# A change to a kernel

A Trainium2 kernel in raw Bass. Each change is traced through the code before it is run; then its result is given, and at the end why.

## The inputs

From the reference program:

~~~python
kernel_name = 'mk_xattn_seq_d4_seqx_r8_2e4dce'
~~~

The reference program's inputs, by name, type and shape:

~~~text
x: float32 [4, 256, 256]
ctx_2048: float32 [4, 256, 256]
mask_BxS2_bf1: bool [4, 256]
L0_xattn_ln1_w: float32 [256]
L0_xattn_ln1_b: float32 [256]
L0_xattn_ln2_w: float32 [256]
L0_xattn_ln2_b: float32 [256]
L0_xattn_maa_x: float32 [256]
L0_xattn_maa_w1: float32 [256, 160]
L0_xattn_maa_w2: float32 [5, 32, 256]
L0_xattn_maa_stack: float32 [5, 256]
L0_xattn_time_decay: float32 [256]
L0_xattn_decay_w1: float32 [256, 64]
L0_xattn_decay_w2: float32 [64, 256]
L0_xattn_faaaa: float32 [32, 8]
L0_xattn_Wr: float32 [256, 256]
L0_xattn_Wk: float32 [256, 256]
L0_xattn_Wv: float32 [256, 256]
L0_xattn_Wg: float32 [256, 256]
L0_xattn_Wo: float32 [256, 256]
L0_xattn_gn_w: float32 [256]
L0_xattn_gn_b: float32 [256]
L0_xattn_ffn_maa_k: float32 [256]
L0_xattn_ffn_maa_r: float32 [256]
L0_xattn_ffn_Wk: float32 [256, 256]
L0_xattn_ffn_Wr: float32 [256, 256]
L0_xattn_ffn_Wv: float32 [256, 256]
L1_xattn_Wq: float32 [256, 256]
L1_xattn_Wk: float32 [256, 256]
L1_xattn_Wv: float32 [256, 256]
L1_xattn_Wo: float32 [256, 256]
L1_xattn_ln_gamma: float32 [256]
L1_xattn_ln_beta: float32 [256]
L1_xattn_gate: float32 [1]
L2_xattn_ln1_w: float32 [256]
L2_xattn_ln1_b: float32 [256]
L2_xattn_ln2_w: float32 [256]
L2_xattn_ln2_b: float32 [256]
L2_xattn_maa_x: float32 [256]
L2_xattn_maa_w1: float32 [256, 160]
L2_xattn_maa_w2: float32 [5, 32, 256]
L2_xattn_maa_stack: float32 [5, 256]
L2_xattn_time_decay: float32 [256]
L2_xattn_decay_w1: float32 [256, 64]
L2_xattn_decay_w2: float32 [64, 256]
L2_xattn_faaaa: float32 [32, 8]
L2_xattn_Wr: float32 [256, 256]
L2_xattn_Wk: float32 [256, 256]
L2_xattn_Wv: float32 [256, 256]
L2_xattn_Wg: float32 [256, 256]
L2_xattn_Wo: float32 [256, 256]
L2_xattn_gn_w: float32 [256]
L2_xattn_gn_b: float32 [256]
L2_xattn_ffn_maa_k: float32 [256]
L2_xattn_ffn_maa_r: float32 [256]
L2_xattn_ffn_Wk: float32 [256, 256]
L2_xattn_ffn_Wr: float32 [256, 256]
L2_xattn_ffn_Wv: float32 [256, 256]
L3_xattn_ln1_scale: float32 [256]
L3_xattn_ln1_offset: float32 [256]
L3_xattn_wq1: float32 [256, 2048]
L3_xattn_bq1: float32 [2048]
L3_xattn_wk1: float32 [256, 2048]
L3_xattn_bk1: float32 [2048]
L3_xattn_wv1: float32 [256, 2048]
L3_xattn_bv1: float32 [2048]
L3_xattn_wo1: float32 [2048, 256]
L3_xattn_bo1: float32 [256]
L3_xattn_bias_k1: float32 [1, 1, 16, 128]
L3_xattn_bias_v1: float32 [1, 1, 16, 128]
L3_xattn_ln2_scale: float32 [256]
L3_xattn_ln2_offset: float32 [256]
L3_xattn_wq2: float32 [256, 2048]
L3_xattn_bq2: float32 [2048]
L3_xattn_wk2: float32 [256, 2048]
L3_xattn_bk2: float32 [2048]
L3_xattn_wv2: float32 [256, 2048]
L3_xattn_bv2: float32 [2048]
L3_xattn_wo2: float32 [2048, 256]
L3_xattn_bo2: float32 [256]
L3_xattn_bias_k2: float32 [1, 1, 16, 128]
L3_xattn_bias_v2: float32 [1, 1, 16, 128]
L3_xattn_ln_mlp_scale: float32 [256]
L3_xattn_ln_mlp_offset: float32 [256]
L3_xattn_w_fc1: float32 [256, 1024]
L3_xattn_b_fc1: float32 [1024]
L3_xattn_w_fc2: float32 [1024, 256]
L3_xattn_b_fc2: float32 [256]
~~~

## The kernel

This version passes the check below. Parts that the changes do not touch are left out, as marked.

~~~python
from contextlib import ExitStack
import concourse.bass as bass
from concourse import mybir
F32 = mybir.dt.float32
F32R = mybir.dt.float32r
U8 = mybir.dt.uint8
ALU = mybir.AluOpType
ACT = mybir.ActivationFunctionType
AX_X = mybir.AxisListType.X
P = 128
B, T, E = 4, 256, 256
NTOK = B * T
C = E // P
TILES = NTOK // P
HALF = 512
# ... lines 16 to 18 left out
HPC = P // D1
H3, D3 = 16, 128
KEYS = T + 2
F3 = 1024
FT = F3 // P
# ... lines 24 to 27 left out
UCOL = 30
NV = UCOL + S
G1, B1, GATE, LN3, BFC1 = 0, 2, 4, 5, 17
BQ, BK, BIASK = (BFC1 + FT + 32 * i for i in range(3))
HMASK = BIASK + 32
NVA = HMASK + HPC
# ... lines 34 to 36 left out
def build_program(nc, x_in, ctx_in, mask_in, prev_in, s0_in, const_in, wrk_in, vec_in, veca_in,
                  w1l_in, w3_in, wv_in, rows_in, bv_in, biasv_in, fc1_in, fc2_in, out):
    with ExitStack() as stack:
        def sem(name):
            return stack.enter_context(nc.semaphore(name))
        def sb(name, shape, dt=F32, where=stack):
            return where.enter_context(nc.sbuf_tensor(name, shape, dt))
        X = sb("X", [P, TILES, E])
# ... lines 45 to 49 left out
        CONST = sb("CONST", [P, 3, P])
        IDENT, CENTER, MEAN8 = CONST[:, 0, :], CONST[:, 1, :], CONST[:, 2, :]
        EPSC = sb("EPSC", [P, 1])
        VEC = sb("VEC", [P, 2, NV])
        VECA = sb("VECA", [P, NVA])
# ... lines 55 to 61 left out
        W1L = sb("W1L", [P, 4, C, E])
# ... lines 63 to 87 left out
        with ExitStack() as scope:
            HF = sb("HF", [P, C, NTOK], F32, scope)
            Hh = sb("Hh", [P, C, NTOK], F32R, scope)
# ... lines 91 to 95 left out
            WOh = sb("WOh", [P, 2, E], F32R, scope)
            WOl = sb("WOl", [P, 2, E], F32R, scope)
# ... lines 98 to 115 left out
            NS3 = sb("NS3", [P, 2, 2], F32, scope)
            RS3 = sb("RS3", [P, 2, 2], F32, scope)
# ... lines 118 to 126 stand in the diff
        FC1 = W1L[:, :, :, :].rearrange("p w c e -> p (w c e)").rearrange("p (c f) -> p c f", c=C)
        FC2 = KV1[:, 0, :].rearrange("p (f e) -> p f e", f=FT)
# ... lines 129 to 152 left out
        banks = [stack.enter_context(nc.psum_tensor(f"bank{i}", [P, 512], F32)) for i in range(8)]
# ... lines 154 to 157 left out
        turned = sem("turned")
        x_sum = sem("x_sum")
# ... lines 160 to 174 left out
        xkr_ready, fk_ready, fk_pos, fk_sq, fr_ready, fr_th, fv_ready, fv_mul = (
# ... lines 176 to 184 left out
        ld_wo, ld_aux, ld_bo, ld_fc1, ld_fc2, ld_bfc2 = (
            sem(n) for n in ("ld_wo", "ld_aux", "ld_bo", "ld_fc1", "ld_fc2", "ld_bfc2"))
        hb_ready = sem("hb_ready")
        h_rows, h_hi, h_lo, wqk_hi, wqk_lo, wo_hi, wo_lo, wv_hi, wv_lo, key_hi, key_lo = (
            sem(n) for n in ("h_rows", "h_hi", "h_lo", "wqk_hi", "wqk_lo", "wo_hi", "wo_lo", "wv_hi", "wv_lo",
                             "key_hi", "key_lo"))
        qk_full, qk_hi, qk_lo, v_full, v_added, v_hi, v_lo, o_full, o_added = (
            sem(n) for n in ("qk_full", "qk_hi", "qk_lo", "v_full", "v_added", "v_hi", "v_lo", "o_full",
                             "o_added"))
        s3_ready, s3_max, s3_shift, p3_ready, p3_inv, p3_scaled, p3_bias, p3_turned, pt3_hi, pt3_lo = (
            sem(n) for n in ("s3_ready", "s3_max", "s3_shift", "p3_ready", "p3_inv", "p3_scaled", "p3_bias",
                             "p3_turned", "pt3_hi", "pt3_lo"))
        c3_ready, c3_hi, c3_lo = sem("c3_ready"), sem("c3_hi"), sem("c3_lo")
        pb_clear, pb_one, aux_ready, waux_out, pb_turned, pbt_out, aux_rows = (
            sem(n) for n in ("pb_clear", "pb_one", "aux_ready", "waux_out", "pb_turned", "pbt_out", "aux_rows"))
        hm_ready, fc1_ready, gelu_out, fc2_ready = (
            sem(n) for n in ("hm_ready", "fc1_ready", "gelu_out", "fc2_ready"))
        stored = sem("stored")
        block = stack.enter_context(nc.Block())
        def lnw(li, col, c):
            return VEC[:, li, col + c:col + c + 1]
        def ln_moments(dve, n, src, pairs):
            tiles = [2 * pair + k for pair in pairs for k in range(2)]
            for m in tiles:
                nc.vector.bn_stats(STAT[:, m, :], src[:, m, :]).then_inc(ln_stats, 1)
            for m in tiles:
                dve.wait_ge(ln_stats, TILES * n + m + 1)
                nc.vector.bn_aggr(MV[:, m, :], STAT[:, m, :]).then_inc(ln_mv, 1)
        def ln_normalise(dve, n, src, pairs, dst=None):
            dst = XNT if dst is None else dst
            for pair in pairs:
                t = slice(2 * pair, 2 * pair + 2)
                dve.wait_ge(ln_root, 4 * n + pair + 1)
                nc.vector.reciprocal(VE[:, t], VL[:, t]).then_inc(ln_inv, 1)
            for pair in pairs:
                dve.wait_ge(ln_inv, 4 * n + pair + 1)
                for m in (2 * pair, 2 * pair + 1):
                    nc.vector.tensor_scalar(dst[:, m, :], src[:, m, :], MV[:, m, 0:1], VE[:, m:m + 1],
                                            ALU.subtract, ALU.mult).then_inc(ln_rows, 1)
# ... lines 224 to 226 left out
        def ln_pair(dve, n, pair, x_count):
            dve.wait_ge(x_sum, x_count)
            ln_dve(dve, n, X, [pair])
        def ln_act(act, n, pairs=(0, 1, 2, 3)):
            for pair in pairs:
                t = slice(2 * pair, 2 * pair + 2)
                act.wait_ge(ln_mv, TILES * n + 2 * pair + 2)
                nc.scalar.activation(VL[:, t], MV[:, t, 1], ACT.Sqrt, bias=EPSC[:, 0:1]).then_inc(ln_root, 1)
        def turn(pe, src, c, hf, where):
            for k in range(4):
# ... lines 237 to 257 stand in the diff
        def earlier(line):
            step = {"qk": 8, "v": 4, "o": 8}
            return [(k, n - step[k]) for k, n in line]
        def products(case, s):
            if case == "prologue":
                at, before, line = 0, [None] * 4, PROLOGUE
# ... lines 264 to 270 stand in the diff
                line, todo = flat(case), slots(case)[s]
                k = sum(len(y) for y in slots(case)[:s])
                return [(*x, PRODUCT_BANKS[(at + k + m) % 4], (before + line)[k + m]) for m, x in enumerate(todo)]
            return [(*x, PRODUCT_BANKS[(at + m) % 4], (before + line)[m]) for m, x in enumerate(todo)]
# ... lines 275 to 281 stand in the diff
                else:
                    eng.wait_ge(o_added, 8 * I + n + 1)
        def attention_pairs(eng, a, pair):
            pair(8 * a, "first")
            with eng.Fori(8 * a + 1, 8 * a + 7) as i:
# ... lines 287 to 291 left out
        def _(sp):
# ... lines 293 to 298 left out
            sp.dma_start(W1L[:, :, :, :], w1l_in).then_inc(ld_w1l, 16)
# ... lines 300 to 305 left out
                            sp.dma_start(dst[p0:p0 + 16, :, :], src[:, 4 * c + b, :]).then_inc(moved[name], 16)
            def rwkv_moves(li):
# ... lines 308 to 313 stand in the diff
                        p0 = 32 * b + 16 * c
                        sp.dma_start(ATT[:, 4 * c + b, :], AS[p0:p0 + 16, :, :]).then_inc(moved[f"a{b // 2}"], 16)
            rwkv_moves(0)
# ... lines 317 to 322 stand in the diff
                             ).then_inc(ld_wqk, 16)
            def load_wo(H):
                sp.dma_start(WO3[:, :], w3_in[bass.ds(H, 1), :, 2, :].rearrange("o p e -> p (o e)")).then_inc(ld_wo3, 16)
            def load_wv(I):
                sp.dma_start(WV3[:, :, :], wv_in[bass.ds(I, 1), :, :, :].rearrange("o p c e -> p (o c) e")
# ... lines 328 to 336 stand in the diff
                sp.wait_ge(wo_lo, 2 * I + 1)
                load_wo(2 * I + 1)
                sp.wait_ge(v_added, 4 * I + 4)
                load_bv(I + 1)
                sp.wait_ge(wv_lo, I + 2)
                load_wv(I + 2)
                sp.wait_ge(wqk_lo, 2 * I + 4)
                load_qk(2 * I + 4)
                sp.wait_ge(wo_lo, 2 * I + 2)
                load_wo(2 * I + 2)
            sp.wait_ge(x_sum, 20)
# ... lines 348 to 351 left out
            sp.wait_ge(wqk_lo, 1)
# ... lines 353 to 368 stand in the diff
            sp.wait_ge(wo_lo, 29)
# ... lines 370 to 372 left out
            sp.wait_ge(wo_lo, 30)
# ... lines 374 to 383 stand in the diff
        @block.tensor
        def _(pe):
            def proj(bank, w, col, rhs, hf, m=0, stride=E):
                for c in range(C):
                    last = nc.tensor.matmul(banks[bank][:, :], w[:, col + stride * c + P * m:col + stride * c + P * m + P],
# ... lines 389 to 404 left out
            def context_rows():
                pe.wait_ge(ln_rows, 2 * TILES)
                for c, hf in TURN_ORDER:
                    turn(pe, XNC, c, hf, LOW)
            def audio_keys(q):
# ... lines 410 to 412 left out
                proj(4 + q, W1L[:, 1, :, :].rearrange("p c e -> p (c e)"), 0, AT, q % 2, q // 2).then_inc(k1_proj, 1)
# ... lines 414 to 419 stand in the diff
                ln_turn(pe, lns[0], where)
# ... lines 421 to 423 left out
                for i, q in enumerate(QUARTERS):
# ... lines 425 to 454 left out
                for q in QUARTERS:
                    c, hf = q // 2, q % 2
                    nc.tensor.matmul(banks[4 + q][:, :], WRK[:, DW2 + P * c:DW2 + P * c + P],
                                     DT[:, hf * HALF:(hf + 1) * HALF], start=True, stop=True).then_inc(proj_ready, 1)
                project(1, WK)
                mix(3)
                project(2, WV)
# ... lines 462 to 467 stand in the diff
                        if q == 0:
                            pe.wait_ge(g_ready, 4)
                        audio_keys(q)
                for n, k in enumerate((0, 1, 2, 3, 4, 5, "bonus", 6, 7)):
# ... lines 472 to 474 left out
                    else:
# ... lines 476 to 481 stand in the diff
                    if k == 1:
# ... lines 483 to 490 left out
                if li == 0:
                    pe.wait_ge(coef_ready, 1)
# ... lines 493 to 502 stand in the diff
                    c, hf = q // 2, q % 2
# ... lines 504 to 587 left out
            rwkv(0, (0, 2), LOW)
            audio()
            rwkv(1, (3, 4), HIGH)
            def three(out_, lh, ll, rh, rl, first, last):
# ... lines 592 to 600 stand in the diff
                    for c in range(C):
                        cs, ts = slice(c * D3, (c + 1) * D3), slice(hf * HALF, (hf + 1) * HALF)
                        last = three(banks[bank][:, :], WQKh[:, pr, w, cs], WQKl[:, pr, w, cs], rh[:, c, ts],
                                     rl[:, c, ts], c == 0, c == C - 1)
                    last.then_inc(qk_full, 1)
                elif kind == "v":
                    pe.wait_ge(wv_lo, I + n // 4 + 1)
                    for k in range(2):
                        for c in range(C):
                            ts = slice((2 * (n % 4) + k) * P, (2 * (n % 4) + k + 1) * P)
                            last = three(banks[bank][:, k * 2 * D3:(k + 1) * 2 * D3], CTh[:, c, ts], CTl[:, c, ts],
                                         WVh[:, c, :], WVl[:, c, :], c == 0, c == C - 1)
                    last.then_inc(v_full, 1)
                else:
# ... lines 615 to 628 stand in the diff
                        pe.wait_ge(p3_ready, 2 * G - 1 + tt)
                    ts = slice((2 * b + tt) * P, (2 * b + tt + 1) * P)
                    three(banks[tt][:, 0:KEYS], Q3h[:, par, ts], Q3l[:, par, ts], K3h[:, par, b, :],
                          K3l[:, par, b, :], True, True).then_inc(s3_ready, 1)
            def turn3(I, s):
                G = 8 * I + s
                pe.wait_ge(p3_scaled, 2 * G + 2)
                if not (isinstance(G, int) and G < 1):
                    pe.wait_ge(pt3_lo, G)
# ... lines 638 to 642 left out
            def values3(I, s):
                G, b, ds_ = 8 * I + s, s % 4, slice((s // 4 % 2) * D3, (s // 4 % 2 + 1) * D3)
                pe.wait_ge(pt3_lo, G + 1)
                pe.wait_ge(v_lo, 4 * I + (b + 1 if s >= 0 else b - 3))
                if not (isinstance(G, int) and G < 1):
                    pe.wait_ge(c3_lo, G)
                for ss in range(2):
                    m = 2 * b + ss
                    last = three(banks[4][:, 0:T], V3h[:, m, ds_], V3l[:, m, ds_],
                                 PT3h[:, s % 2, ss, :], PT3l[:, s % 2, ss, :], ss == 0, ss == 1)
                last.then_inc(c3_ready, 1)
# ... lines 654 to 660 stand in the diff
                    if lagged(case, s, 1):
                        turn3(I, s - 1)
                    for x in proj_[1:]:
                        product(I, *x)
# ... lines 665 to 713 stand in the diff
                for f in range(FT):
# ... lines 715 to 732 left out
        def _(act):
# ... lines 734 to 737 left out
            def context_rows():
                for i, (c, hf) in enumerate(TURN_ORDER):
                    act.wait_ge(turned, 8 + i + 1)
                    nc.scalar.activation(AT[:, 4 * c + 2 * hf:4 * c + 2 * hf + 2, :],
                                         banks[2 * c + hf][:, :].rearrange("p (b t) -> p b t", b=2), ACT.Identity,
                                         scale=VECA[:, G1 + c:G1 + c + 1],
                                         bias=VECA[:, B1 + c:B1 + c + 1]).then_inc(at_ready, 1)
# ... lines 745 to 751 left out
            def shifted_rows(li, n_ln, n_turn, w, b, prev, where):
# ... lines 753 to 756 left out
                for i, (c, hf) in enumerate(TURN_ORDER):
                    if i == 2 and n_ln:
                        ln_act(act, n_ln, (3,))
                    act.wait_ge(turned, 4 * n_turn + i + 1)
                    nc.scalar.activation(XN[:, 4 * c + 2 * hf:4 * c + 2 * hf + 2, 1:T + 1],
                                         banks[where[2 * c + hf]][:, :].rearrange("p (b t) -> p b t", b=2),
                                         ACT.Identity, scale=lnw(li, w, c), bias=lnw(li, b, c)).then_inc(xn_ready, 1)
            def take(q, dst, func=ACT.Copy, sem_=None, **kw):
# ... lines 765 to 770 stand in the diff
                    context()
                    ln_act(act, 1)
                for i, q in enumerate(QUARTERS):
# ... lines 774 to 803 left out
                for k in range(S):
                    nc.scalar.activation(RK[:, k, :], RS[:, k, :], ACT.Copy,
                                         scale=VEC[:, li, UCOL + k:UCOL + k + 1]).then_inc(coef_ru, 1)
# ... lines 807 to 812 stand in the diff
                    if k == 3:
                        act.wait_ge(coef_sum, li + 1)
                        nc.scalar.copy(CF[:, :], banks[4][:, 0:T]).then_inc(coef_ready, 1)
                for q in range(2):
                    act.wait_ge(summed, 9 * (li + 1))
                    nc.scalar.copy(AS[:, 2 * q:2 * q + 2, :],
                                   banks[q][:, :].rearrange("p (b t) -> p b t", b=2)).then_inc(att_out, 1)
# ... lines 820 to 825 stand in the diff
                    take(q, SQ, ACT.Square).then_inc(squared, 1)
                for i, q in enumerate(QUARTERS):
                    c, hf = q // 2, q % 2
                    v = slice(4 * c + 2 * hf, 4 * c + 2 * hf + 2)
                    act.wait_ge(gvar, 4 * li + i + 1)
                    nc.scalar.activation(SD[:, v, :], banks[q][:, :].rearrange("p (b t) -> p b t", b=2), ACT.Ln,
                                         bias=EPSC[:, 0:1]).then_inc(glog, 1)
# ... lines 833 to 843 left out
                for pair in range(4):
                    act.wait_ge(fr_ready, 4 * li + pair + 1)
                    nc.scalar.activation(RR[:, 2 * pair:2 * pair + 2, :],
                                         banks[pair][:, :].rearrange("p (b t) -> p b t", b=2), ACT.Tanh,
                                         scale=0.5).then_inc(fr_th, 1)
# ... lines 849 to 899 left out
            def wv_high(I):
                act.wait_ge(ld_wv, 16 * (I + 1))
                nc.scalar.copy(WVh[:, :, :], WV3[:, :, :]).then_inc(wv_hi, 1)
            def key_bias(H, par):
                act.wait_ge(hb_ready, H + 1)
                nc.scalar.copy(K3h[:, par, :, T:KEYS],
                               HB[:, par, 2:3].unsqueeze(2).to_broadcast([P, B, 2])).then_inc(key_hi, 1)
            def take_high(I, kind, n, bank, before):
# ... lines 908 to 914 stand in the diff
                    else:
# ... lines 916 to 921 stand in the diff
                    nc.scalar.copy(V3h[:, m:m + 2, :], V3[:, n % 2, :, :]).then_inc(v_hi, 1)
            def turned_high(I, s):
                act.wait_ge(p3_turned, 8 * I + s + 1)
                nc.scalar.copy(PT3h[:, s % 2, :, :],
                               banks[2][:, :].rearrange("p (s t) -> p s t", s=2)).then_inc(pt3_hi, 1)
            def weights3(I, s):
# ... lines 928 to 932 left out
                for tt in range(2):
                    nc.scalar.activation(P3[:, s % 2, tt, 0:T + 1], banks[tt][:, 0:T + 1], ACT.Exp,
                                         scale=D3 ** -0.5, bias=NS3[:, s % 2, tt:tt + 1],
                                         accum_out=RS3[:, s % 2, tt:tt + 1]).then_inc(p3_ready, 1)
            def context_high(I, s):
                act.wait_ge(c3_ready, 8 * I + s + 1)
                nc.scalar.copy(C3h[:, (s // 4) % 2, (s % 4) * T:(s % 4 + 1) * T], banks[4][:, 0:T]).then_inc(c3_hi, 1)
# ... lines 940 to 946 stand in the diff
                    if lagged(case, s, 1):
# ... lines 948 to 953 stand in the diff
                        qk_high(2 * I + 2, 0)
# ... lines 955 to 961 left out
                        key_bias(2 * I + 2, 0)
# ... lines 963 to 1000 stand in the diff
                hf, f = n // FT, n % FT
                act.wait_ge(fc1_ready, n + 1)
                nc.scalar.activation(G3[:, f, hf * HALF:(hf + 1) * HALF], banks[4 + n % 4][:, :], ACT.Gelu,
                                     bias=VECA[:, BFC1 + f:BFC1 + f + 1]).then_inc(gelu_out, 1)
        @block.vector
        def _(dve):
# ... lines 1007 to 1138 left out
            def audio():
# ... lines 1140 to 1163 left out
                def body(i, c, c_next, last=False):
                    for j in range(8):
# ... lines 1166 to 1181 left out
                        if b and not (last and j > 4):
                            h, par, c_ = 2 * i + j // 4 + 1, (j // 4 + 1) % 2, c if j < 4 else c_next
# ... lines 1184 to 1204 left out
                for pair in range(4):
                    dve.wait_ge(out1_ready, pair + 1)
                    nc.vector.scalar_tensor_tensor(X[:, 2 * pair:2 * pair + 2, :],
                                                   banks[pair][:, :].rearrange("p (m d) -> p m d", m=2),
                                                   GT[:, 0:1], X[:, 2 * pair:2 * pair + 2, :], ALU.mult,
                                                   ALU.add).then_inc(x_sum, 1)
# ... lines 1211 to 1213 left out
            audio()
            rwkv(1, 4, 12, next_ln=5)
# ... lines 1216 to 1222 stand in the diff
                                                       HB[:, pr, 0:1],
                                                       Q3h[:, pr, v].bitcast(F32), ALU.add,
                                                       ALU.subtract).then_inc(qk_lo, 1)
                    else:
                        v = slice(2 * hf, 2 * hf + 2)
                        nc.vector.scalar_tensor_tensor(K3l[:, pr, v, 0:T],
                                                       banks[bank][:, :].rearrange("p (b t) -> p b t", b=2),
                                                       HB[:, pr, 1:2],
                                                       K3h[:, pr, v, 0:T].bitcast(F32), ALU.add,
                                                       ALU.subtract).then_inc(qk_lo, 1)
                elif kind == "v":
                    dve.wait_ge(v_full, 4 * I + n + 1)
                    dve.wait_ge(ld_bv, 16 * (I + n // 4 + 1))
                    if not (isinstance(I, int) and 4 * I + n < 2):
                        dve.wait_ge(v_lo, 4 * I + n - 1)
                    nc.vector.tensor_tensor(V3[:, n % 2, :, :],
                                            banks[bank][:, :].rearrange("p (m d) -> p m d", m=2),
                                            BV[:, :].unsqueeze(1).to_broadcast([P, 2, 2 * D3]),
                                            ALU.add).then_inc(v_added, 1)
                else:
                    v = slice(2 * (n % 4), 2 * (n % 4) + 2)
                    dve.wait_ge(o_full, 8 * I + n + 1)
                    nc.vector.tensor_tensor(X[:, v, :], banks[bank][:, :].rearrange("p (m d) -> p m d", m=2),
                                            X[:, v, :], ALU.add).then_inc(o_added, 1)
# ... lines 1247 to 1268 left out
            def context_low(I, s):
                pr, v = (s // 4) % 2, slice((s % 4) * T, (s % 4 + 1) * T)
# ... lines 1271 to 1276 left out
            def key_bias_low(H, par):
                dve.wait_ge(key_hi, H + 1)
                nc.vector.tensor_tensor(K3l[:, par, :, T:KEYS],
                                        HB[:, par, 2:3].unsqueeze(2).to_broadcast([P, B, 2]),
                                        K3h[:, par, :, T:KEYS].bitcast(F32), ALU.subtract).then_inc(key_lo, 1)
            for a in range(2):
# ... lines 1283 to 1289 stand in the diff
                        if lagged(case, s, 4):
                            n = s - 4
                            if s:
                                take_low(I, *[x for x in products(case, s - 1) if x[0] == "o"][0])
# ... lines 1294 to 1314 left out
                        if s == 4 and not final:
                            dve.wait_ge(qk_lo, 8 * I + 8)
                            dve.wait_ge(key_lo, 2 * I + 2)
                            head_biases(2 * I + 3, 1)
# ... lines 1319 to 1362 stand in the diff
            def rwkv(li):
                for n in range(5):
                    for i, q in enumerate(QUARTERS):
# ... lines 1366 to 1368 left out
                        nc.gpsimd.tensor_tensor(X5[n % 3][:, v, :], X5[n % 3][:, v, :], XN[:, v, 1:T + 1],
                                                ALU.add).then_inc(x5_ready, 1)
# ... lines 1371 to 1385 left out
            def audio():
# ... lines 1387 to 1389 left out
                def scale(i, j):
# ... lines 1391 to 1514 left out
~~~

## The check

Each version is built for the chip and then run in the instruction-level simulator with its race detector on. The run must end, and the outputs must be finite and agree with the reference within bounds. A version can fail by a data race, a semaphore race, a deadlock, NaN or inf, wrong values, a read of memory that it has not written, or a refusal by the build. The simulator fills memory that was never written with NaN and refuses most reads of bytes that still belong to an earlier tile.

## Change 1, to the kernel above

~~~diff
--- before.py
+++ after.py
@@ -118,9 +118,10 @@
             RI3 = sb("RI3", [P, 2, 2], F32, scope)
             PB = sb("PB", [P, TILES, 32], F32, scope)
             PBT = sb("PBT", [32, NTOK], F32, scope)
-            BVD = sb("BVD", [P, H3, 32], F32, scope)
-            WAUX = sb("WAUX", [32, E], F32, scope)
         WOALL = KV1[:, :, :].rearrange("p k (h e) -> p (k h) e", e=E)
+        AUX = W1L[:, :, :, :].rearrange("p w c e -> p (w c e)")
+        BVD = AUX[:, 0:H3 * 32].rearrange("p (h k) -> p h k", h=H3)
+        WAUX = [AUX[0:32, H3 * 32 + E * a:H3 * 32 + E * (a + 1)] for a in range(2)]
         with ExitStack() as scope:
             HM3 = sb("HM3", [P, C, NTOK], F32, scope)
             G3 = sb("G3", [P, FT, NTOK], F32, scope)
@@ -237,21 +238,23 @@
                 last = nc.tensor.transpose(banks[where[2 * c + hf]][:, k * P:(k + 1) * P],
                                            src[:, 4 * hf + k, c * P:(c + 1) * P], IDENT)
             last.then_inc(turned, 1)
-        def ln_turn(pe, n, where):
-            for hf in range(2):
+        def ln_turn(pe, n, where, halves=(0, 1)):
+            for hf in halves:
                 pe.wait_ge(ln_rows, TILES * n + 4 * hf + 4)
                 for c in range(C):
                     turn(pe, XNT, c, hf, where)
-        LOW, HIGH, MIXED = (0, 1, 2, 3), (4, 5, 6, 7), (2, 3, 6, 7)
+        LOW, HIGH, SPARE = (0, 1, 2, 3), (4, 5, 6, 7), (0, 1, 2, 4)
         TURN_ORDER = [(c, hf) for hf in range(2) for c in range(C)]
         def g_par(j):
             return j % 2
         PRODUCT_BANKS = (3, 5, 6, 7)
         PROJ = [[("v", 1), ("qk", 4)], [("v", 2), ("qk", 5)], [("v", 3), ("qk", 6)], [("qk", 7)], [("qk", 8)],
                 [("qk", 9)], [("qk", 10)], [("v", 4), ("qk", 11)]]
-        PROLOGUE = [("qk", 0), ("qk", 1), ("v", 0), ("qk", 2), ("qk", 3)]
+        PROLOGUE = [("qk", 1), ("qk", 3), ("v", 0), ("qk", 0), ("qk", 2)]
+        PLACE = {1: 0, 3: 1, 0: 2, 2: 3}
         def slots(case):
             return [[x for x in PROJ[s] if case != "last" or s < 4]
+                    + ([("pb", s - 6)] if case == "last" and s >= 6 else [])
                     + ([("o", s - 3)] if case != "first" or s >= 3 else []) for s in range(8)]
         def flat(case):
             return [x for y in slots(case) for x in y]
@@ -264,7 +267,7 @@
                 todo = PROLOGUE
             elif case == "end":
                 at, before = len(PROLOGUE + flat("first") + flat("last")), flat("last")[-4:]
-                line = todo = [("o", 5), ("o", 6), ("o", 7)]
+                line = todo = [("pb", 2), ("o", 5), ("pb", 3), ("o", 6), ("o", 7)]
             else:
                 at = len(PROLOGUE) + (0 if case == "first" else len(flat("first")))
                 before = PROLOGUE[-4:] if case == "first" else earlier(flat("steady")[-4:])
@@ -275,7 +278,9 @@
         def wait_taken(eng, I, product):
             if product is not None:
                 kind, n = product
-                if kind == "qk":
+                if kind == "pb":
+                    eng.wait_ge(pbt_out, 4 * (I // 8) + n + 1)
+                elif kind == "qk":
                     eng.wait_ge(qk_lo, 8 * I + n + 1)
                 elif kind == "v":
                     eng.wait_ge(v_added, 4 * I + n + 1)
@@ -308,6 +313,10 @@
                 to_scan(WT, WS, "w", decay_e, 4 * li)
                 for n, (src, dst, name) in enumerate(((KT, KS, "k"), (VT, VS, "v"), (RT, RS, "r"))):
                     to_scan(src, dst, name, proj_out, 18 * li + 6 + 4 * n)
+                if li == 1:
+                    sp.wait_ge(aux_ready, 1)
+                    load_aux(1)
+                    load_output_bias(0)
                 sp.wait_ge(att_out, 4 * (li + 1))
                 for b in range(B):
                     for c in range(C):
@@ -317,6 +326,14 @@
             sp.wait_ge(x_sum, 8)
             sp.dma_start(MU8[:, :], mask_in.to_broadcast([P, B * T])).then_inc(ld_mask, 16)
             sp.dma_start(WRK[:, :], wrk_in[1]).then_inc(ld_wrk, 16)
+            def load_aux(a):
+                sp.dma_start(WOALL, w3_in[H3 * a:H3 * (a + 1), :, 2, :].rearrange("h p e -> p h e")).then_inc(ld_wo, 16)
+                sp.dma_start(BVD, biasv_in[a]).then_inc(ld_aux, 16)
+            def load_output_bias(a):
+                sp.wait_ge(waux_out, a + 1)
+                sp.dma_start(WAUX[a][H3:H3 + 1, :], rows_in[a:a + 1, :]).then_inc(ld_bo, 16)
+            sp.wait_ge(x_sum, 12)
+            load_aux(0)
             rwkv_moves(1)
             def load_qk(H):
                 sp.dma_start(WQK[:, :, :], w3_in[bass.ds(H, 1), :, 0:2, :].rearrange("o p w e -> p (o w) e")
@@ -328,9 +345,6 @@
                              ).then_inc(ld_wv, 16)
             def load_bv(I):
                 sp.dma_start(BV[:, :], bv_in[bass.ds(I, 1), :].to_broadcast([P, 2 * D3])).then_inc(ld_bv, 16)
-            def load_aux(a):
-                sp.dma_start(WOALL, w3_in[H3 * a:H3 * (a + 1), :, 2, :].rearrange("h p e -> p h e")).then_inc(ld_wo, 16)
-                sp.dma_start(BVD[:, :, :], biasv_in[a]).then_inc(ld_aux, 16)
             def pair_loads(I):
                 sp.wait_ge(wqk_lo, 2 * I + 3)
                 load_qk(2 * I + 3)
@@ -353,16 +367,12 @@
             load_qk(1)
             sp.wait_ge(wv_lo, 1)
             load_wv(1)
-            load_aux(0)
-            sp.dma_start(FC1, fc1_in).then_inc(ld_fc1, 16)
+            load_output_bias(1)
+            sp.dma_start(FC2, fc2_in).then_inc(ld_fc2, 16)
             sp.dma_start(BFC2[:, :], rows_in[2:3, :].to_broadcast([P, E])).then_inc(ld_bfc2, 16)
             sp.wait_ge(wqk_lo, 2)
             load_qk(2)
-            with sp.Fori(0, 8) as i:
-                pair_loads(i)
-            sp.wait_ge(x_sum, 24)
-            load_aux(1)
-            with sp.Fori(8, 14) as i:
+            with sp.Fori(0, 14) as i:
                 pair_loads(i)
             sp.wait_ge(wqk_lo, 31)
             load_qk(31)
@@ -374,10 +384,10 @@
             load_wo(30)
             sp.wait_ge(wo_lo, 31)
             load_wo(31)
-            sp.wait_ge(aux_ready, 2)
-            sp.dma_start(FC2, fc2_in).then_inc(ld_fc2, 16)
+            sp.wait_ge(o_full, 128)
+            sp.dma_start(FC1, fc1_in).then_inc(ld_fc1, 16)
             for pair in range(4):
-                sp.wait_ge(x_sum, 30 + pair)
+                sp.wait_ge(x_sum, 22 + pair)
                 sp.dma_start(out.rearrange("b (h p) d -> p (b h) d", p=P)[:, 2 * pair:2 * pair + 2, :],
                              X[:, 2 * pair:2 * pair + 2, :]).then_inc(stored, 16)
             sp.wait_ge(stored, 64)
@@ -414,6 +424,13 @@
             def audio_values(pair):
                 pe.wait_ge(k1_out, pair + 1)
                 rows(4 + pair, W1L[:, 2, :, :].rearrange("p c e -> p (c e)"), AT, pair).then_inc(v1_proj, 1)
+            def bias_products(a, bank):
+                pe.wait_ge(ld_wo, 16 * (a + 1))
+                pe.wait_ge(ld_aux, 16 * (a + 1))
+                for h in range(H3):
+                    last = nc.tensor.matmul(banks[bank][0:32, 0:E], BVD[:, h, :], WOALL[:, h, :], start=(h == 0),
+                                            stop=(h == H3 - 1))
+                last.then_inc(aux_ready, 1)
             def rwkv(li, lns, where):
                 if li == 0:
                     pe.wait_ge(ld_small, 80)
@@ -462,6 +479,8 @@
                 mix(4)
                 project(3, WR)
                 project(4, WG)
+                if li == 1:
+                    bias_products(0, 3)
                 if li == 0:
                     context_rows()
                     for q in range(4):
@@ -476,6 +495,8 @@
                         pe.wait_ge(read_out, 8 * li + k + 1)
                         src = MK[k % 2]
                     for q in range(4):
+                        if li == 1 and n == 0 and q == 3:
+                            pe.wait_ge(waux_out, 1)
                         last = nc.tensor.matmul(banks[q][:, :], IDENT, src[:, 2 * q:2 * q + 2, :],
                                                 start=(n == 0), stop=(n == 8), skip_group_check=True)
                     last.then_inc(summed, 1)
@@ -493,10 +514,14 @@
                     for pair in range(4):
                         audio_values(pair)
                     pe.wait_ge(v1_ready, 4)
+                if li == 1:
+                    bias_products(1, 7)
                 for q in QUARTERS:
                     c, hf = q // 2, q % 2
                     if c == 0:
                         pe.wait_ge(moved[f"a{hf}"], 64 * (li + 1))
+                    if q == 3 and li == 1:
+                        pe.wait_ge(waux_out, 2)
                     nc.tensor.matmul(banks[4 + q][:, :], CENTER, ATT[:, 4 * c + 2 * hf:4 * c + 2 * hf + 2, :],
                                      start=True, stop=True).then_inc(centered, 1)
                 for i, q in enumerate(QUARTERS):
@@ -592,9 +617,14 @@
                 nc.tensor.matmul(out_, lh, rh, start=first, stop=False)
                 nc.tensor.matmul(out_, lh, rl, start=False, stop=False)
                 return nc.tensor.matmul(out_, ll, rh, start=False, stop=last)
-            def product(I, kind, n, bank, before):
+            def product(I, kind, n, bank, before, prologue=False):
                 wait_taken(pe, I, before)
-                if kind == "qk":
+                if kind == "pb":
+                    pe.wait_ge(p3_bias, 8 * I + 5 + n)
+                    for k in range(2):
+                        last = nc.tensor.transpose(banks[bank][0:32, k * P:(k + 1) * P], PB[:, 2 * n + k, :], IDENT)
+                    last.then_inc(pb_turned, 1)
+                elif kind == "qk":
                     pr, hf, w = (n // 4) % 2, (n // 2) % 2, n % 2
                     pe.wait_ge(wqk_lo, 2 * I + n // 4 + 1)
                     rh, rl = ((Hh, Hl), (CTh, CTl))[w]
@@ -615,14 +645,23 @@
                     pr = (n // 4) % 2
                     pe.wait_ge(c3_lo, 8 * I + n + 1)
                     pe.wait_ge(wo_lo, 2 * I + n // 4 + 1)
+                    a = I // 8 if isinstance(I, int) else 0
+                    ends = isinstance(I, int) and I % 8 == 7 and n >= 4
+                    if ends:
+                        pe.wait_ge(pbt_out, 4 * a + n - 3)
+                        pe.wait_ge(ld_bo, 16 * (a + 1))
                     for tt in range(2):
                         ts = slice((2 * (n % 4) + tt) * P, (2 * (n % 4) + tt + 1) * P)
                         last = three(banks[bank][:, tt * E:(tt + 1) * E], C3h[:, pr, ts], C3l[:, pr, ts],
-                                     WOh[:, pr, :], WOl[:, pr, :], True, True)
+                                     WOh[:, pr, :], WOl[:, pr, :], True, not ends)
+                        if ends:
+                            last = nc.tensor.matmul(banks[bank][:, tt * E:(tt + 1) * E], PBT[0:32, ts], WAUX[a],
+                                                    start=False, stop=True)
                     last.then_inc(o_full, 1)
             def scores3(I, s):
                 par, b, G = s // 4, s % 4, 8 * I + s
-                pe.wait_ge(qk_lo, 8 * I + 4 * par + 2 * (b // 2) + 2)
+                first = isinstance(I, int) and I % 8 == 0 and par == 0
+                pe.wait_ge(qk_lo, 8 * I + 4 * par + (b // 2 + 3 if first else 2 * (b // 2) + 2))
                 pe.wait_ge(key_lo, 2 * I + par + 1)
                 for tt in range(2):
                     if not (isinstance(G, int) and G < 1):
@@ -654,7 +693,7 @@
             def pair(I, case):
                 for s in range(8):
                     todo = products(case, s)
-                    proj_ = [x for x in todo if x[0] != "o"]
+                    proj_ = [x for x in todo if x[0] in ("qk", "v")]
                     scores3(I, s)
                     if proj_:
                         product(I, *proj_[0])
@@ -665,49 +704,33 @@
                     if lagged(case, s, 2):
                         values3(I, s - 2)
                     for x in todo:
-                        if x[0] == "o":
+                        if x[0] in ("pb", "o"):
                             product(I, *x)
-            def bias_products(a):
-                pe.wait_ge(p3_ready, 128 * (a + 1))
-                pe.wait_ge(ld_wo, 16 * (a + 1))
-                pe.wait_ge(ld_aux, 16 * (a + 1))
-                for h in range(H3):
-                    last = nc.tensor.matmul(banks[0][0:32, 0:E], BVD[:, h, :], WOALL[:, h, :], start=(h == 0),
-                                            stop=(h == H3 - 1))
-                last.then_inc(aux_ready, 1)
-            def bias_rows(a):
-                pe.wait_ge(p3_bias, 64 * (a + 1))
-                pe.wait_ge(pt3_lo, 64 * (a + 1))
-                for m in range(TILES):
-                    last = nc.tensor.transpose(banks[2 + m // 4][0:32, (m % 4) * P:(m % 4 + 1) * P], PB[:, m, :], IDENT)
-                    if m % 4 == 3:
-                        last.then_inc(pb_turned, 1)
-                pe.wait_ge(pbt_out, 2 * (a + 1))
-                pe.wait_ge(ld_bo, 16 * (a + 1))
-                pe.wait_ge(c3_lo, 64 * (a + 1))
-                for pair in range(4):
-                    for k in range(2):
-                        m = 2 * pair + k
-                        last = nc.tensor.matmul(banks[(0, 1, 4, 5)[pair]][:, k * E:(k + 1) * E],
-                                                PBT[0:32, m * P:(m + 1) * P], WAUX[0:32, :], start=True, stop=True)
-                    last.then_inc(aux_rows, 1)
             for a in range(2):
-                pe.wait_ge(fr_th, 8)
-                ln_turn(pe, 5 + a, MIXED if a else LOW)
-                pe.wait_ge(h_lo, 4 * (a + 1))
-                for x in products("prologue", 0):
+                first = products("prologue", 0)
+                ln_turn(pe, 5 + a, SPARE, [0])
+                if a:
+                    pe.wait_ge(o_added, 64)
+                else:
+                    pe.wait_ge(x_sum, 20)
+                for x in first[0:2]:
+                    product(8 * a, *x)
+                ln_turn(pe, 5 + a, SPARE, [1])
+                product(8 * a, *first[2])
+                for hf, x in enumerate(first[3:]):
+                    pe.wait_ge(h_lo, 4 * a + 2 * hf + 2)
                     product(8 * a, *x)
                 attention_pairs(pe, a, pair)
                 I, ends = 8 * a + 7, products("end", 0)
-                bias_products(a)
                 turn3(I, 7)
+                product(I, *ends[0])
                 values3(I, 6)
-                product(I, *ends[0])
-                values3(I, 7)
                 product(I, *ends[1])
                 product(I, *ends[2])
-                bias_rows(a)
-            ln_turn(pe, 7, MIXED)
+                values3(I, 7)
+                product(I, *ends[3])
+                product(I, *ends[4])
+            ln_turn(pe, 7, SPARE)
             pe.wait_ge(ld_fc1, 16)
             pe.wait_ge(hm_ready, 4)
             for hf in range(2):
@@ -765,6 +788,9 @@
                 c, hf = q // 2, q % 2
                 return nc.scalar.activation(dst[:, 4 * c + 2 * hf:4 * c + 2 * hf + 2, :],
                                             banks[4 + q][:, :].rearrange("p (b t) -> p b t", b=2), func, **kw)
+            def bias_rows(a, bank):
+                act.wait_ge(aux_ready, a + 1)
+                nc.scalar.copy(WAUX[a], banks[bank][0:32, 0:E]).then_inc(waux_out, 1)
             def rwkv(li, lns, turns, where):
                 shifted_rows(li, lns[0], turns[0], LN1W, LN1B, 1, where)
                 if li == 0:
@@ -807,6 +833,8 @@
                 if li == 0:
                     for q in range(4):
                         audio_keys(q)
+                else:
+                    bias_rows(0, 3)
                 for k in range(2, S):
                     act.wait_ge(read_out, 8 * li + k - 1)
                     first_state(k)
@@ -820,6 +848,8 @@
                 if li == 0:
                     for pair in range(4):
                         audio_values(pair)
+                else:
+                    bias_rows(1, 7)
                 nc.scalar.activation(VL[:, 0:1], EPSC[:, 0:1], ACT.Ln)
                 for i, q in enumerate(QUARTERS):
                     act.wait_ge(centered, 4 * li + i + 1)
@@ -908,7 +938,7 @@
                 if kind == "qk":
                     pr, hf = (n // 4) % 2, (n // 2) % 2
                     act.wait_ge(hb_ready, 2 * I + n // 4 + 1)
-                    act.wait_ge(qk_full, 8 * I + n + 1)
+                    act.wait_ge(qk_full, 8 * I + (PLACE[n] if n < 4 else n) + 1)
                     if n % 2 == 0:
                         nc.scalar.activation(Q3h[:, pr, hf * HALF:(hf + 1) * HALF], banks[bank][:, :], ACT.Identity,
                                              bias=HB[:, pr, 0:1]).then_inc(qk_hi, 1)
@@ -916,6 +946,9 @@
                         nc.scalar.activation(K3h[:, pr, 2 * hf:2 * hf + 2, 0:T],
                                              banks[bank][:, :].rearrange("p (b t) -> p b t", b=2), ACT.Identity,
                                              bias=HB[:, pr, 1:2]).then_inc(qk_hi, 1)
+                elif kind == "pb":
+                    act.wait_ge(pb_turned, 4 * (I // 8) + n + 1)
+                    nc.scalar.copy(PBT[0:32, n * T:(n + 1) * T], banks[bank][0:32, 0:T]).then_inc(pbt_out, 1)
                 elif kind == "v":
                     m = 2 * (n % 4)
                     act.wait_ge(v_added, 4 * I + n + 1)
@@ -940,7 +973,7 @@
             def pair(I, case):
                 final = isinstance(I, int) and I == 15
                 for s in range(8):
-                    todo = [x for x in products(case, s) if x[0] != "o"]
+                    todo = [x for x in products(case, s) if x[0] in ("qk", "v")]
                     weights3(I, s)
                     if todo:
                         take_high(I, *todo[0])
@@ -948,6 +981,9 @@
                         turned_high(I, s - 1)
                     for x in todo[1:]:
                         take_high(I, *x)
+                    for x in products(case, s):
+                        if x[0] == "pb":
+                            take_high(I, *x)
                     if lagged(case, s, 2):
                         context_high(I, s - 2)
                     if s == 0 and not final:
@@ -963,38 +999,51 @@
                     if s == 3 and not final:
                         wv_high(I + 1)
             for a in range(2):
-                ln_act(act, 5 + a)
+                if a == 0:
+                    ln_act(act, 5)
+                def h_row(i):
+                    c, hf = TURN_ORDER[i]
+                    act.wait_ge(turned, 28 + 4 * a + i + 1)
+                    v = slice(hf * HALF, (hf + 1) * HALF)
+                    nc.scalar.activation(HF[:, c, v], banks[SPARE[2 * c + hf]][:, :], ACT.Identity,
+                                         scale=VECA[:, LN3 + 4 * a + c:LN3 + 4 * a + c + 1],
+                                         bias=VECA[:, LN3 + 4 * a + 2 + c:LN3 + 4 * a + 3 + c]).then_inc(h_rows, 1)
+                def h_high(i):
+                    c, hf = TURN_ORDER[i]
+                    v = slice(hf * HALF, (hf + 1) * HALF)
+                    act.wait_ge(h_rows, 4 * a + i + 1)
+                    nc.scalar.copy(Hh[:, c, v], HF[:, c, v]).then_inc(h_hi, 1)
+                first = products("prologue", 0)
                 if a == 0:
                     qk_high(0, 0)
                     wv_high(0)
                     key_bias(0, 0)
+                h_row(0)
+                h_row(1)
+                h_high(0)
+                h_high(1)
+                take_high(8 * a, *first[0])
+                h_row(2)
+                h_row(3)
+                h_high(2)
+                h_high(3)
+                take_high(8 * a, *first[1])
+                for x in first[2:]:
+                    take_high(8 * a, *x)
                 if a == 0:
                     qk_high(1, 1)
-                for i, (c, hf) in enumerate(TURN_ORDER):
-                    act.wait_ge(turned, 28 + 4 * a + i + 1)
-                    v = slice(hf * HALF, (hf + 1) * HALF)
-                    nc.scalar.activation(HF[:, c, v], banks[(MIXED if a else LOW)[2 * c + hf]][:, :], ACT.Identity,
-                                         scale=VECA[:, LN3 + 4 * a + c:LN3 + 4 * a + c + 1],
-                                         bias=VECA[:, LN3 + 4 * a + 2 + c:LN3 + 4 * a + 3 + c]).then_inc(h_rows, 1)
-                    act.wait_ge(h_rows, 4 * a + i + 1)
-                    nc.scalar.copy(Hh[:, c, v], HF[:, c, v]).then_inc(h_hi, 1)
-                for x in products("prologue", 0):
-                    take_high(8 * a, *x)
                 attention_pairs(act, a, pair)
-                act.wait_ge(aux_ready, a + 1)
-                nc.scalar.copy(WAUX[0:32, :], banks[0][0:32, 0:E]).then_inc(waux_out, 1)
-                act.wait_ge(waux_out, a + 1)
-                act.dma_start(WAUX[16:17, :], rows_in[a:a + 1, :]).then_inc(ld_bo, 16)
-                turned_high(8 * a + 7, 7)
-                context_high(8 * a + 7, 6)
-                context_high(8 * a + 7, 7)
-                for k in range(2):
-                    act.wait_ge(pb_turned, 2 * a + k + 1)
-                    nc.scalar.copy(PBT[0:32, k * HALF:(k + 1) * HALF], banks[2 + k][0:32, :]).then_inc(pbt_out, 1)
-            ln_act(act, 7)
+                I, ends = 8 * a + 7, products("end", 0)
+                turned_high(I, 7)
+                take_high(I, *ends[0])
+                context_high(I, 6)
+                ln_act(act, 6 + a, [0])
+                take_high(I, *ends[2])
+                context_high(I, 7)
+                ln_act(act, 6 + a, [1, 2, 3])
             for i, (c, hf) in enumerate(TURN_ORDER):
                 act.wait_ge(turned, 36 + i + 1)
-                nc.scalar.activation(HM3[:, c, hf * HALF:(hf + 1) * HALF], banks[MIXED[2 * c + hf]][:, :], ACT.Identity,
+                nc.scalar.activation(HM3[:, c, hf * HALF:(hf + 1) * HALF], banks[SPARE[2 * c + hf]][:, :], ACT.Identity,
                                      scale=VECA[:, LN3 + 8 + c:LN3 + 9 + c],
                                      bias=VECA[:, LN3 + 10 + c:LN3 + 11 + c]).then_inc(hm_ready, 1)
             for n in range(2 * FT):
@@ -1216,7 +1265,7 @@
             def take_low(I, kind, n, bank, before):
                 if kind == "qk":
                     pr, hf = (n // 4) % 2, (n // 2) % 2
-                    dve.wait_ge(qk_hi, 8 * I + n + 1)
+                    dve.wait_ge(qk_hi, 8 * I + (PLACE[n] if n < 4 else n) + 1)
                     if n % 2 == 0:
                         v = slice(hf * HALF, (hf + 1) * HALF)
                         nc.vector.scalar_tensor_tensor(Q3l[:, pr, v], banks[bank][:, :],
@@ -1283,7 +1332,7 @@
                 def pair(I, case):
                     final = isinstance(I, int) and I == 15
                     for s in range(8):
-                        todo = [x for x in products(case, s) if x[0] != "o"]
+                        todo = [x for x in products(case, s) if x[0] in ("qk", "v")]
                         row_max(I, s)
                         if lagged(case, s, 1):
                             keep_bias(I, s - 1, a)
@@ -1319,44 +1368,56 @@
                         if s == 5 and not final:
                             dve.wait_ge(hb_ready, 2 * I + 3)
                             key_bias_low(2 * I + 2, 0)
-                dve.wait_ge(x_sum, 20 + 4 * a)
                 if a == 0:
                     head_biases(0, 0)
                     head_biases(1, 1)
                     key_bias_low(0, 0)
+                if a:
+                    dve.wait_ge(pb_turned, 4)
                 nc.vector.memset(PB[:, :, :], 0.0).then_inc(pb_clear, 1)
                 dve.wait_ge(pb_clear, a + 1)
                 nc.vector.memset(PB[:, :, 16:17], 1.0).then_inc(pb_one, 1)
-                for i, (c, hf) in enumerate(TURN_ORDER):
+                def h_low(i):
+                    c, hf = TURN_ORDER[i]
                     dve.wait_ge(h_hi, 4 * a + i + 1)
                     v = slice(hf * HALF, (hf + 1) * HALF)
                     nc.vector.tensor_tensor(Hl[:, c, v], HF[:, c, v], Hh[:, c, v].bitcast(F32),
                                             ALU.subtract).then_inc(h_lo, 1)
-                for x in products("prologue", 0):
+                first = products("prologue", 0)
+                h_low(0)
+                h_low(1)
+                take_low(8 * a, *first[0])
+                h_low(2)
+                h_low(3)
+                for x in first[1:]:
                     take_low(8 * a, *x)
                 dve.wait_ge(pb_one, a + 1)
                 attention_pairs(dve, a, pair)
                 I, ends = 8 * a + 7, products("end", 0)
+                def moments(k):
+                    dve.wait_ge(o_added, 8 * I + 5 + k)
+                    ln_moments(dve, 6 + a, X, [k])
                 keep_bias(I, 7, a)
-                take_low(I, *products("last", 7)[0])
+                take_low(I, *[x for x in products("last", 7) if x[0] == "o"][0])
                 turned_low(I, 7)
                 context_low(I, 6)
-                take_low(I, *ends[0])
+                moments(0)
+                ln_normalise(dve, 6 + a, X, [0])
+                take_low(I, *ends[1])
                 context_low(I, 7)
-                take_low(I, *ends[1])
-                take_low(I, *ends[2])
-                dve.wait_ge(o_added, 64 * (a + 1))
-                for pair in range(4):
-                    dve.wait_ge(aux_rows, 4 * a + pair + 1)
-                    nc.vector.tensor_tensor(X[:, 2 * pair:2 * pair + 2, :],
-                                            banks[(0, 1, 4, 5)[pair]][:, :].rearrange("p (m d) -> p m d", m=2),
-                                            X[:, 2 * pair:2 * pair + 2, :], ALU.add).then_inc(x_sum, 1)
-                    ln_pair(dve, 6 + a, pair, 20 + 4 * a + pair + 1)
+                moments(1)
+                take_low(I, *ends[3])
+                ln_normalise(dve, 6 + a, X, [1])
+                moments(2)
+                take_low(I, *ends[4])
+                ln_normalise(dve, 6 + a, X, [2])
+                moments(3)
+                ln_normalise(dve, 6 + a, X, [3])
             dve.wait_ge(ln_rows, 64)
             dve.wait_ge(ld_bfc2, 16)
             nc.vector.tensor_tensor(X[:, :, :], X[:, :, :], BFC2[:, :].unsqueeze(1).to_broadcast([P, TILES, E]),
                                     ALU.add).then_inc(x_sum, 1)
-            dve.wait_ge(x_sum, 29)
+            dve.wait_ge(x_sum, 21)
             add_rows(fc2_ready, 0, (0, 1, 2, 3))
         @block.gpsimd
         def _(pool):
~~~

### Trace

1. The hunks in order.
   - BVD and WAUX become views of W1L: BVD is columns 0 to 511, WAUX[a] is partitions 0 to 31 of columns 512+256a onward.
   - `ln_turn` takes halves. MIXED becomes SPARE (banks 0, 1, 2, 4). PROLOGUE is reordered with PLACE, and "pb" products join "last" and "end".
   - SP: `load_aux(0)` moves behind x_sum 12. `load_aux(1)` and `load_output_bias(0)` go into `rwkv_moves(1)`, `load_output_bias(1)` comes later, and FC2 and FC1 swap times.
   - PE: `bias_products` uses banks 3 and 7 in rwkv(1). The o products add a PBT × WAUX matmul. `scores3` waits change.
   - ACT: `bias_rows`, the pb takes, split h rows, split ln_act.
   - DVE: split h_low, moments between takes, x_sum totals lowered by 8.

2. W1L and KV1 as staging. `sp.wait_ge(x_sum, 12)` is 8 + 4, the four audio adds, each fed by out1_ready, so the PE reads of W1L are over. Any other late reader of KV1 would be in left-out lines. `load_aux(1)` follows aux_ready 1, raised by the last matmul that reads BVD and WOALL. FC2 (KV1[:, 0], 2048 floats) follows waux_out 2, hence aux_ready 2. FC1 covers all 2048 floats of W1L and waits for o_full 128 = 16 pairs × 8, the last reader of WAUX. Closed.

3. Bank 3 in rwkv(1). The li = 0 branch writes banks 0 to 3 at the same spot through `context_rows`. For li = 1 their last printed readers are the audio adds, before LN 4. The summing matmul with n == 0, q == 3 waits waux_out 1. Bank 7: centering q == 3 waits waux_out 2. The bank's earlier readers, those of the gate projection, are in left-out lines, so that side stays unproved.

4. The prologue by hand: qk1 bank 3, qk3 bank 5, v0 bank 6, qk0 bank 7, qk2 bank 3. The odd qk products and v0 use CTh, not Hh. qk2 first waits qk_lo 8I+2, which is qk1 and qk3 taken. qk0 waits h_lo 4a+2 (both c of half 0) and qk2 waits 4a+4. Takes wait for PLACE + 1: qk1 1, qk3 2, qk0 3, qk2 4. "first" starts at 5, bank 5, with qk_lo 8I+4, which also covers its later weak wait for qk0. `scores3` waits 3 for b = 0, 1 (both K halves and Q half 0) and 4 for b = 2, 3. Closed.

5. Is there a cycle in the prologue? PE: turn half 0, qk1, qk3, turn half 1, v0, qk0, qk2. ACT: h rows 0, 1, take qk1, h rows 2, 3, take qk3, v0, qk0, qk2. DVE: h_low 0, 1, qk1, h_low 2, 3, then the rest. Each waits only on an earlier item. No cycle.

6. The removed `pe.wait_ge(fr_th, 8)`. Half 0 writes banks 0 and 2. Its wait, ln_rows 44, needs ln_root from ACT square roots issued behind all four Tanh reads. The Trainium skill calls ScalarE's queue strict FIFO. Banks 3 and 5 follow x_sum 20. At a = 1 banks 0 and 2 follow ln_rows 52, which lies behind keep_bias 7 and turned_low 7, and the product banks follow o_added 64. Closed for the printed readers.

7. Bank rotation. "first" has 17 entries, "steady" 20 (a multiple of 4), "last" 7 + 2 + 8 = 17. "end" starts at 5 + 17 + 17 = 39, bank 7. Its predecessors are pb0, o3, pb1, o4, pb2, and pb0 sits at 22 + 13 = 35, bank 7. They agree. pb n waits p3_bias 8I+5+n, keep_bias of s = 4+n, the last head for that batch. o4 to o7 wait pbt_out 4a+1 to 4a+4.

8. The tail. DVE takes o4, runs context_low 6, moments(0) at o_added 8I+5, then waits ln_root. ACT has taken pb2 and context_high 6 before `ln_act(..., [0])`. PE order is turn 7, pb2, values 6, o5, pb3, values 7, o6, o7, and nothing in it precedes its supplier. The PB memset at a = 1 waits pb_turned 4. x_sum runs 20, then 21 for BFC2, then 22 to 25, matching SP's 22 + pair. Closed.

9. The extra matmul. PBT is [32, 128] and WAUX[a] [32, 256], both F32, giving 128 rows by 256 columns, with `start=False, stop=True` after `not ends` held the group open. The group for tt = 0 ends before tt = 1 starts in the same bank, so the cleared bits do no harm.

10. Who orders the bias-row DMAs? Both run `sp.dma_start(WAUX[a][H3:H3 + 1, :], rows_in[a:a + 1, :]).then_inc(ld_bo, 16)`. The first is issued after waux_out 1, the second after waux_out 2. The only printed reader of ld_bo is PE's `pe.wait_ge(ld_bo, 16 * (a + 1))`, reached in pair 7 and pair 15. Does SP wait, between the two, on anything that implies the first landed? Its printed waits are att_out, x_sum 20, wqk_lo 1, wv_lo 1 and waux_out 2. None follows a wait on ld_bo. SP issues the second before pair 7 can finish, since load_qk(2) comes behind it. So both increments are outstanding to one semaphore with respect to PE's wait for 16.

11. Does the shared SP queue order them? The Trainium skill on DMA says completion is not FIFO per issuing engine. It also says that two DMAs in flight on one semaphore let a wait for the first pass on the second's increments, and asks for one semaphore per in-flight slot. A [1, 256] row may use few engines, so part of the 16 can arrive at once. Wait 16 can thus be met by a mixture.

12. Was this so before? ACT issued the row-1 DMA after waux_out 2, behind aux_ready 2, behind PE's earlier ld_bo 16 wait, so the count was unambiguous. Of the other reused load semaphores, ld_wo and ld_aux are serialised by aux_ready 1, ld_wqk by wqk_lo, ld_bv by v_added. The ATT moves even use separate a0 and a1 semaphores. ld_bo alone has lost its handshake.

13. Weighing. Values would very probably be right, since the first row lands long before pair 7. No certain deadlock, bank conflict or read of unwritten bytes was found. Bank 7 in step 3 is the weaker doubt. The ld_bo wait of 16, which either DMA's increments can meet, is present on every schedule, and a detector that follows order rather than time should report it. The residual doubt is whether the checker treats one queue's DMAs as ordered. Forecast: a semaphore race.

Verdict before the run: it fails with a semaphore race (chance of passing: 36 in 100).

### Result

The version failed with a semaphore race.

~~~text
SemaphoreRace: PE (I-2915) waits for semaphore $196 ld_bo >= 16, which can be met by SP (I-160) (incremented it to 16) and also by SP (I-180) (incremented it to 32): on hardware the wait may pass after either.
~~~

## Trying a fix

Step 10 found this: I-160 fits `load_output_bias(0)` on SP, I-180 `load_output_bias(1)`, I-2915 PE's wait for `ld_bo` 16 at a = 0. The fix makes SP see the first load complete before issuing the second; the gap between them is the one place needed. No other printed semaphore shows the slip.

~~~diff
--- before.py
+++ after.py
@@ -368,4 +368,5 @@
             sp.wait_ge(wv_lo, 1)
             load_wv(1)
+            sp.wait_ge(ld_bo, 16)
             load_output_bias(1)
             sp.dma_start(FC2, fc2_in).then_inc(ld_fc2, 16)
~~~

The second load's increments now follow all 16 of the first, so PE's wait for 16 has one meaning and its wait for 32 keeps its count. The new wait depends only on a DMA that SP has already issued, so it closes no cycle and moves no byte. The remaining risk is a fault the first message hid, chiefly bank 7's earlier reader in rwkv(1) or another left-out use of KV1 or W1L. Chance of passing: 82 in 100.

The patched version passed the check.

The run confirms that the added wait removes the `ld_bo` fault, and the check found no other fault behind it; the patched version was not run on a chip. It cures the fault: the second row's increments now follow all 16 of the first. It gives up the chance of both rows being in flight together, and the SP loads behind the wait, the second row's and FC2 among them, are held until row 0 has landed. The early staging stays.

## Why change 1 failed

Between DMAs on one semaphore, as here, an increment that a wait for a count did not count is safe only when it is ordered after that wait, or after the increments that the wait counted. That is settled from the tools' source. The second row's load had neither order.

In the passing kernel ACT issued that row only after waux_out 2, hence aux_ready 2, which PE raised after its wait for 16 in the first half.

By the Trainium skill's page on DMA, PE's wait for 16 does not by itself show that row 16 of `WAUX[0]` has landed. PE first waits for it at o4, in the last slot of pair 7, so the first row has nearly eight pairs of work in which to land, and actual harm is improbable.

The trace in hindsight. The forecast of a semaphore race was right. Steps 10 to 12 decided it, and they hold. The counts of step 7, recounted, hold too: 17, 20 and 17 entries, and 39 gives bank 7. The result settles step 13's residual doubt: the checker does not treat the two DMAs of the SP queue as ordered for this wait. The patched version keeps bank 7's use in centering, so the doubt of step 3, which rested on left-out lines, did not show as a fault in the simulator; for the chip that remains unproved.

To carry over. When a load that shares its semaphore with an earlier load is moved earlier or to another queue, check that the second is still issued only after the wait on the first, or after a wait for the first load's own completion; otherwise wait for the full total.
